# A change to a kernel

A Trainium2 kernel in raw Bass. Each change is traced through the code before it is run; then its result is given, and at the end why.

## The inputs

From the reference program:

~~~python
kernel_name = 'mk_cond_resid_d4_seqx_r2_0bb943'
~~~

The reference program's inputs, by name, type and shape:

~~~text
x: float32 [8, 512, 512]
fside_BxSxS_0: float32 [8, 512, 512]
itok_B_18_1004: int32 [8]
itok_B_0_5: int32 [8]
itok_B_0_8: int32 [8]
itok_B_0_3: int32 [8]
L0_cond_Wq: float32 [512, 512]
L0_cond_bq: float32 [512]
L0_cond_Wk: float32 [512, 512]
L0_cond_bk: float32 [512]
L0_cond_Wv: float32 [512, 512]
L0_cond_bv: float32 [512]
L0_cond_Wo: float32 [512, 512]
L0_cond_bo: float32 [512]
L0_cond_b_prev: float32 [1, 1, 512]
L0_cond_b_self: float32 [1, 1, 512]
L1_cond_braak_embed: float32 [6, 512]
L2_cond_W1: float32 [10, 512, 128]
L2_cond_b1: float32 [10, 128]
L2_cond_W2: float32 [10, 128, 512]
L2_cond_b2: float32 [10, 512]
L2_cond_gamma: float32 [10, 512]
L2_cond_beta: float32 [10, 512]
L3_cond_lora_A: float32 [4, 16, 512]
L3_cond_lora_B: float32 [4, 512, 16]
L3_cond_lang_embed: float32 [4, 512]
~~~

## The kernel

This version passes the check below. Parts that the changes do not touch are left out, as marked.

~~~python
from contextlib import ExitStack
import numpy as np
import concourse.bass as bass
from concourse import mybir
F32 = mybir.dt.float32
F16 = mybir.dt.float16
I32 = mybir.dt.int32
ALU = mybir.AluOpType
ACT = mybir.ActivationFunctionType
AX_X = mybir.AxisListType.X
B, S, D = 8, 512, 512
H, DH = 16, 32
P = 128
NT = S // P
ND = D // P
NG, NJ = H // 4, 4
NSTEP = NG * NT
STAGES, LANGS, A, RLANGS, RANK = 6, 10, 128, 4, 16
SCALE = 1.0 / float(DH) ** 0.5
EPS = 1e-5
WS = 64.0
# ... lines 22 to 36 left out
def order_mid(tail, head):
# ... lines 38 to 50 left out
    for g in range(1, NG):
        slots += parts(("K", g)) + parts(("Q", g)) + parts(("KS", g))
# ... lines 53 to 55 left out
    opens = [slots.index(("Q", g)) + OPEN[g] for g in range(NG)]
    maxima = [("SMAX", g, u, v) for g in range(NG) for u in range(2 * NT) for v in range(2)]
    out, later = [], {}
    f16_at = slots.index(("KS", NG - 1)) + F16_AFTER
    for n in range(NT):
        later[f16_at + 4 * n] = [] if tail else [("F16", n)]
    rows = sums = False
    for i, step in enumerate(slots):
# ... lines 64 to 73 left out
        if rows and not sums and i >= late and not adapters:
            out.append(("SROW",))
            sums = True
        if step[0] in ("K", "Q"):
            later.setdefault(i + 1, []).append(("HALF",) + step)
        if step[0] == "KS":
# ... lines 80 to 82 left out
    assert rows and i >= max(later)
    return out + [a for a in adapters if a] + ([] if sums else [("SROW",)])
# ... lines 85 to 91 stand in the diff
ORDER_L1 = ([("WOP", 1), ("WOP", 2), ("WO", 0), ("WO", 1), ("WOP", 3), ("X1T", 0), ("X1T", 1), ("WO", 2),
             ("WO", 3), ("S1", 0), ("X1T", 2), ("S1", 1), ("X1T", 3), ("P1T", 0), ("S1", 2),
             ("P1T", 1), ("PV1", 0), ("S1", 3), ("P1T", 2), ("PV1", 1), ("P1T", 3), ("PV1", 2), ("PV1", 3)])
def home_banks():
    home = {}
    n = m = 0
    for step in order_mid(False, True):
        if step[0] in ("Q", "K", "KS", "VS", "V"):
# ... lines 100 to 108 left out
    for t in range(NT):
        home.update({("WO", t): (4, 6)[t // 2], ("X1T", t): t % 2, ("P1T", t): t % 2, ("S1", t): 2 + t % 2,
                     ("PV1", t): (4, 6)[t % 2], ("NIN", t): (4, 6)[t % 2], ("IN", NT + t): 2 + t % 2})
# ... lines 112 to 121 left out
def order_last():
    norm = {t: [("NORM", t, n) for n in range(NORM_PIECES)] for t in (0, 2)}
    cut = ORDER_L1.index(("PV1", 1)) + 1
# ... lines 125 to 132 left out
def plan_banks():
    home = home_banks()
    where, count = {}, {k: int(k == 2) for k in (0, 1, 2, 3, 4, 6)}
    def give(step, b, k=None):
        if step in home:
            k = home[step] if k is None else k
            where[step, b] = (k, count[k])
            count[k] += 1
    for n in range(NT):
        give(("NIN", n), -1)
    for step in order_mid(False, True):
        give(step, 0)
    for i in range(B):
        for step in order_attention():
# ... lines 147 to 157 left out
def build_program(nc, x, f, len_, stage_, lang_, rlang_, Wq, bq, Wk, bk, Wv, bv, Wo, bo, b_prev, b_self,
                  embed, W1, b1, W2, b2, gamma, beta, lora_A, lora_B, lang_embed, out):
    ctx = ExitStack()
    with ctx:
        def sb(name, shape, dt=F32):
            return ctx.enter_context(nc.sbuf_tensor(name, shape, dt))
        def sem(name):
            return ctx.enter_context(nc.semaphore(name))
        ident = sb("ident", [P, P])
        w_hi = sb("w_hi", [P, 4, ND, D], F16)
        w_lo = sb("w_lo", [P, 4, ND, D], F16)
        ones = sb("ones", [P, 1])
        vecs = sb("vecs", [20, P])
        cols = sb("cols", [P, 20])
        vec16 = sb("vec16", [P, ND, 2, 2], F16)
# ... lines 173 to 178 stand in the diff
        tiles_in = sb("tiles_in", [P, NT, D])
        xT = sb("xT", [P, 2, ND, S], F16)
        fT = sb("fT", [P, 2, ND, S], F16)
        split16 = sb("split16", [P, 2, NT, 2, D], F16)
        qk32 = sb("qk32", [P, 3, S])
        half = sb("half", [P, 2, 4, S], F16)
        prod = sb("prod", [P, S])
        KQ = sb("KQ", [P, NJ, NG, 2, S], F16)
        V = sb("V", [P, NT, D])
# ... lines 188 to 192 left out
        x1 = sb("x1", [P, NT, D])
        ecol = sb("ecol", [P, NT + ND * LR])
        q1 = sb("q1", [P, 2, D])
        q1T = sb("q1T", [P, 2, 2, ND, P], F16)
# ... lines 197 to 201 left out
        y = sb("y", [P, 2, D])
        st = sb("st", [P, 2, 8])
        lowT = sb("lowT", [P, 2, P])
        w1 = sb("w1", [P, ND, A])
        w2 = sb("w2", [P, D])
        b1c = sb("b1c", [P, 1])
        b2r = sb("b2r", [P, D])
        gr = sb("gr", [P, D])
        br = sb("br", [P, D])
        small = sb("small", [LR, D])
        smallb = sb("smallb", [P, ND, RANK])
        smallb4 = sb("smallb4", [P, ND, ND, LR])
        erow = sb("erow", [NT, P])
        lowB = sb("lowB", [P, D])
# ... lines 216 to 226 left out
        head_rows32 = t2[0:NROWS, :].rearrange("p (g n) -> p g n", g=NG)
        W_ORDER = (1, 0, 2, 3)
# ... lines 229 to 234 stand in the diff
        lone = {k: ctx.enter_context(nc.psum_tensor(f"bank{k}", [P, 512], F32)) for k in range(4)}
        pair = {k: ctx.enter_context(nc.psum_tensor(f"banks{k}", [P, 2, 512], F32)) for k in (4, 6)}
# ... lines 237 to 240 left out
        def bank(step, b=0):
            k = place(step, b)[0]
            return lone[k] if k < 4 else pair[k]
# ... lines 244 to 252 left out
        def wait_full(eng, step, b):
            k, c = place(step, b)
            eng.wait_ge(full[k], c + 1)
# ... lines 256 to 258 left out
        def done(step, b=0):
            return full[place(step, b)[0]]
        def read(step, b=0):
            return free[place(step, b)[0]]
        vec_in = sem("vec_in")
        bo_in = sem("bo_in")
# ... lines 265 to 271 stand in the diff
        sel_ready = sem("sel_ready")
        rows_ready = sem("rows_ready")
        stack_rows = sem("stack_rows")
        w_hi_done = sem("w_hi_done")
        w_lo_done = sem("w_lo_done")
        sums_done = sem("sums_done")
        bias_full = sem("bias_full")
        bias_done = sem("bias_done")
# ... lines 280 to 282 left out
        tile_in = [sem(f"tile_in{n}") for n in range(NT)]
        in_hi = sem("in_hi")
        x_hi = sem("x_hi")
        x_lo = sem("x_lo")
        xt_in = sem("xt_in")
        ft_in = sem("ft_in")
        f_hi = sem("f_hi")
        f_lo = sem("f_lo")
# ... lines 291 to 337 left out
        def hi_lo(eng, out_ap, left, right, first=True, last=True, part=None):
            pairs = [(l[lh], r[rh]) for l, r in zip(left, right) for lh, rh in ((0, 0), (1, 0), (0, 1))]
            each = len(pairs) // PARTS
            at = range(len(pairs)) if part is None else range(part * each, (part + 1) * each)
# ... lines 342 to 346 left out
        def _(eng):
# ... lines 348 to 368 left out
            def split(high, low, src, high_done, count, low_done):
                eng.tensor_tensor(high, src, ones[:, 0:1].to_broadcast([P, S]), ALU.mult).then_inc(high_done, 1)
                eng.wait_ge(high_done, count)
                eng.tensor_tensor(low, src, high, ALU.subtract).then_inc(low_done, 1)
            def mid(tail, head, i, order=None):
                b = i + 1 if tail else i
                for step in order or order_mid(tail, head):
# ... lines 376 to 382 stand in the diff
                        if g >= 2:
                            eng.wait_ge(stacked[g - 2], b * DMAS_PER_STACK + DMAS_PER_STACK)
                        elif tail:
                            eng.wait_ge(stacked[NG - 2 + g], i * DMAS_PER_STACK + DMAS_PER_STACK)
                        hi = 0 if k else 2
                        split(half[:, g % 2, hi, :], half[:, g % 2, hi + 1, :], qk32[:, 2 if k else g % 2, :],
                              qk_hi, b * 2 * NG + 2 * g + 2 - k, qk_lo)
                    elif step[0] == "X2T":
# ... lines 391 to 398 left out
                        eng.tensor_tensor(xb[:, t % 2, :], x1[:, t, :], b2r[:, :], ALU.add).then_inc(xb_done, 1)
                    elif step[0] == "NORM" and step[2] == 0:
                        for t in (step[1], step[1] + 1):
                            wait_full(eng, ("X2T", t), i)
                            eng.wait_ge(xb_done, i * NT + t + 1)
                            eng.tensor_tensor(x1[:, t, :], x1[:, t, :], br[:, :], ALU.add).then_inc(xg_done, 1)
                    elif step[0] == "SCALE":
                        t = step[1]
                        eng.wait_ge(normed, i * NT + t + 1)
                        eng.tensor_tensor(y[:, t % 2, :], y[:, t % 2, :], gr[:, :], ALU.mult).then_inc(scaled, 1)
                        eng.wait_ge(scaled, i * NT + t + 1)
                        eng.wait_ge(xg_done, i * NT + t + 1)
                        eng.tensor_tensor(x1[:, t, :], y[:, t % 2, :], x1[:, t, :], ALU.add).then_inc(x3_done, 1)
            def split_x(i):
                b = i + 1
# ... lines 414 to 420 stand in the diff
                b = i + 1
# ... lines 422 to 428 stand in the diff
                eng.wait_ge(x_in, i * 16 + 16)
                for t in range(NT):
                    eng.tensor_tensor(x1[:, t, :], x1[:, t, :], bo_rows[:, :], ALU.add).then_inc(x_bo, 1)
# ... lines 432 to 438 left out
            add_bo(B - 1)
# ... lines 440 to 448 stand in the diff
                if isinstance(b, int):
# ... lines 450 to 452 left out
                eng.dma_start(tiles_in[:, t, :], rows).then_inc(tile_in[t], 16)
# ... lines 454 to 457 left out
            def mid(tail, head, i, order=None):
                b = i + 1 if tail else i
                for step in order or order_mid(tail, head):
                    if step[0] == "HALF":
                        g, k = step[2], int(step[1] == "K")
                        if g == 0 and k:
                            row = mask_dram[bass.ds(b, 1), :] if tail else mask_dram[b:b + 1, :]
                            if tail:
# ... lines 466 to 471 left out
                        if not k:
                            eng.wait_ge(qk_lo, b * 2 * NG + 2 * g + 2)
                            for r, parts in enumerate((slice(0, 3, 2), slice(1, 3), slice(0, 4, 3))):
# ... lines 475 to 490 left out
            def params(i):
# ... lines 492 to 507 left out
                for dst, src in ((b2r, b2), (gr, gamma), (br, beta)):
                    eng.dma_start(dst[:, :], src[bass.ds(lang, 1), :].to_broadcast([P, D])).then_inc(par_in, 16)
            def language_row(i):
                rlang = eng.value_load(idx[0:1, bass.ds(i + 2 * B, 1)], min_val=0, max_val=RLANGS - 1)
                wait_read(eng, ("PREPB",), i)
# ... lines 513 to 522 stand in the diff
                                        split16[:, b % 2, n, :, :].rearrange("p h n -> p (h n)")).then_inc(landed, 16)
            def turn_tiles(i):
                b = i + 1
                wait_full(eng, ("WO", NT - 1), i)
                for n in range(NT):
                    eng.wait_ge(x_lo, i * NT + n + 1)
                    turn(xT, n, b, xt_in)
                wait_full(eng, ("S1", NT - 1), i)
                for n in range(NT):
                    eng.wait_ge(f_lo, b * NT + n + 1)
                    turn(fT, n, b, ft_in)
            def prefetch(i):
                for t in range(NT):
                    eng.wait_ge(f_lo, i * NT + t + 1)
# ... lines 537 to 550 stand in the diff
            for i in range(B - 1):
                params(i)
                prefetch(i)
                language_row(i)
                load_f(i)
# ... lines 556 to 558 left out
            language_row(B - 1)
            mid(True, False, B - 1, [step for step in order_last() if step in ADAPTER_STEPS])
# ... lines 561 to 571 stand in the diff
                wait_full(eng, step, b)
                eng.activation(big_t[:, 0, :, n * P:(n + 1) * P], tile_of(step, b).rearrange("p (t n) -> p t n", t=ND),
                               ACT.Copy).then_inc(in_hi, 1)
            def mid(tail, head, i, order=None):
                b = i + 1 if tail else i
                for step in order or order_mid(tail, head):
# ... lines 578 to 588 stand in the diff
                            eng.wait_ge(qk_lo, b * 2 * NG - 1)
                        elif not k and g >= 2:
                            eng.wait_ge(qk_lo, b * 2 * NG + 2 * g - 2)
                            wait_read(eng, ("KS", g - 2), b)
                        elif not k and tail:
                            eng.wait_ge(qk_lo, i * 2 * NG + 2 * NG - 2 + 2 * g)
                            wait_read(eng, ("KS", NG - 2 + g), i)
                        eng.activation(qk32[:, 2 if k else g % 2, :], bank(step, b)[:, :], ACT.Identity,
# ... lines 597 to 603 stand in the diff
                                       ).then_inc(read(step, i), 1)
                    elif kind == "V":
                        wait_full(eng, step, b)
                        eng.activation(V[:, step[1], :], bank(step, i)[:, :], ACT.Copy, scale=1.0 / WS
# ... lines 608 to 615 left out
                    elif kind == "NEG":
                        wait_full(eng, ("SELF", NG - 1), b)
                        if tail:
                            eng.wait_ge(norms_done, b)
                        for t in range(NT):
                            op = eng.activation(self2[:, 0, t * P:(t + 1) * P], lone[3][t * DH:t * DH + H, 0:P],
                                                ACT.Copy, scale=-1.0)
# ... lines 623 to 626 left out
                    elif kind == "X2T":
                        t = step[1]
                        wait_full(eng, step, i)
                        eng.activation(x2T[:, t % 2, :], bank(step, i)[:, :], ACT.Copy).then_inc(read(step, i), 1)
# ... lines 631 to 648 left out
            def attention(i):
# ... lines 650 to 660 left out
                eng.activation(lowB[:, :], lone[2][:, :], ACT.Copy).then_inc(read(("PREPB",)), 1)
                wait_full(eng, ("PREPA",), i)
                eng.activation(ecol[:, :], lone[3][:, 0:NT + ND * LR], ACT.Copy).then_inc(read(("PREPA",)), 1)
            def layer1(i, head, order=ORDER_L1):
                for step in order:
                    kind = step[0]
                    t = step[-1]
                    if kind == "X1T":
                        wait_full(eng, step, i)
                        eng.activation(q1T[:, t % 2, 0, :, :], bank(step, i)[:, :].rearrange("p (t n) -> p t n", t=ND),
                                       ACT.Copy).then_inc(q1_hi, 1)
# ... lines 672 to 684 left out
                    elif kind == "P1T":
# ... lines 686 to 688 left out
                        eng.activation(p1T[:, t % 2, 0, :, :], bank(step, i)[:, :].rearrange("p (t n) -> p t n", t=NT),
                                       ACT.Copy, scale=PS).then_inc(p1_hi, 1)
# ... lines 691 to 693 left out
            eng.dma_start(lens_i[:, :], len_.rearrange("(n a) -> n a", a=1)).then_inc(len_in, 16)
            for n, v in enumerate((stage_, lang_, rlang_)):
# ... lines 696 to 702 stand in the diff
                layer1(i, True)
                mid(True, True, i)
# ... lines 705 to 711 left out
        def _(eng):
# ... lines 713 to 716 left out
            for j in range(NJ):
                for g in range(NG):
                    eng.memset(head_cols[DH * j:DH * j + DH, g, NG * j + g:NG * j + g + 1], 1.0 / WS
                               ).then_inc(rows_ready, 1)
            def vectors16():
                both = cols[:, 12:20].rearrange("p (v d) -> p d v", v=2)
# ... lines 723 to 725 left out
                eng.tensor_tensor(vec16[:, :, 1, :], both, vec16[:, :, 0, :], ALU.subtract).then_inc(vec_lo, 1)
            eng.wait_ge(full[2], 1)
            eng.tensor_copy(cols[:, :], lone[2][:, 0:20]).then_inc(free[2], 1)
            vectors16()
            def mask_and_rows():
                eng.wait_ge(len_in, 16)
                eng.tensor_copy(lens_f[:, :], lens_i[:, :]).then_inc(len_cast, 1)
                eng.wait_ge(len_cast, 1)
# ... lines 734 to 770 stand in the diff
                eng.wait_ge(in_hi, high_count)
                eng.tensor_tensor(big_t[:, 1, :, at], tile_of(step, b).rearrange("p (t n) -> p t n", t=ND),
                                  big_t[:, 0, :, at], ALU.subtract).then_inc(read(step), 1)
            def add_values(step, i):
# ... lines 775 to 778 left out
                eng.scalar_tensor_tensor(out=x1[:, t, :], in0=tile_of(step, i), scalar=rrec[:, t:t + 1],
                                         in1=x1[:, t, :], op0=ALU.mult, op1=ALU.add).then_inc(read(step, i), 1)
            def norm_piece(t, piece, i):
# ... lines 782 to 785 left out
                for n in range(piece * each, min(piece * each + each, NEWTON)):
# ... lines 787 to 790 left out
                    if n == 0:
                        op = eng.tensor_scalar(var, st[:, :, 2], 1.0 / D, EPS, ALU.mult, ALU.add)
                    elif n == 1:
                        op = eng.tensor_scalar(c_int, si[:, :, 3], 1, None, ALU.logical_shift_right)
                    elif n == 2:
                        op = eng.tensor_scalar(r_int, c_int, -1, 0x5F3759DF, ALU.mult, ALU.add)
                    elif n % 4 == 3:
                        op = eng.tensor_tensor(c, r, r, ALU.mult)
                    elif n % 4 == 0:
                        op = eng.tensor_tensor(c, c, var, ALU.mult)
                    elif n % 4 == 1:
                        op = eng.tensor_scalar(c, c, -0.5, 1.5, ALU.mult, ALU.add)
                    else:
                        op = eng.tensor_tensor(r, r, c, ALU.mult)
                    op.then_inc(newton, 1)
                if piece == NORM_PIECES - 1:
                    eng.wait_ge(newton, base + NEWTON)
                    for n in range(2):
                        eng.tensor_scalar(y[:, n, :], y[:, n, :], st[:, n, 1:2], st[:, n, 4:5], ALU.add, ALU.mult
                                          ).then_inc(normed, 1)
            def mid(tail, head, i, order=None):
                b = i + 1 if tail else i
                for step in order or order_mid(tail, head):
                    kind = step[0]
# ... lines 815 to 833 stand in the diff
                            wait_full(eng, ("SELF", NG - 1), i)
# ... lines 835 to 840 stand in the diff
                        h = NG * (2 * q + v) + g
                        wait_full(eng, step, b)
                        eng.tensor_reduce(nmx[:, t, h:h + 1], bank(step, i)[:, v, :], AX_X, ALU.max, negate=True
                                          ).then_inc(max_done, 1)
                    elif kind == "MROW":
                        wait_full(eng, step, b)
                        wait_read(eng, ("SELF", NG - 1), b)
                        if tail:
# ... lines 849 to 852 left out
                        eng.tensor_tensor(self2[:, 1, :], shift[:, :], bank(step, i)[0:H, 0, :], ALU.subtract
                                          ).then_inc(read(step, i), 1)
                        eng.tensor_tensor(self2[:, 0, :], shift[:, :], self2[:, 0, :], ALU.subtract
                                          ).then_inc(self_diff, 2)
                    elif kind == "SROW":
                        wait_full(eng, step, b)
                        eng.wait_ge(self_exp, b + 1)
                        eng.tensor_tensor(norms[:, 0, :], bank(step, i)[0:H, 0, :], self2[:, 1, :], ALU.mult
                                          ).then_inc(read(step, i), 1)
                        wait_read(eng, step, b)
                        eng.tensor_tensor(norms[:, 0, :], norms[:, 0, :], self2[:, 0, :], ALU.add).then_inc(den, 1)
                        eng.wait_ge(den, b * 2 + 1)
                        eng.reciprocal(norms[:, 0, :], norms[:, 0, :]).then_inc(den, 1)
                        if tail:
                            eng.wait_ge(stored, b * NT * 16)
                        eng.wait_ge(den, b * 2 + 2)
                        eng.tensor_tensor(norms[:, 1, :], norms[:, 0, :], self2[:, 0, :], ALU.mult
                                          ).then_inc(norms_done, 1)
                        eng.wait_ge(norms_done, b + 1)
                        eng.tensor_scalar(norms16[0:H, :, :], norms[:, :, :], RS, None, ALU.mult).then_inc(norms_hi, 1)
# ... lines 873 to 906 left out
            def finish_group(g, i):
# ... lines 908 to 913 left out
                eng.tensor_tensor(t2[:, :], t1[:, :], vsT[:, g, :], ALU.add).then_inc(att_f32, 1)
                eng.wait_ge(att_f32, i * NG + g + 1)
                eng.tensor_scalar(aT[:, 0, g, :], t2[:, :], cols[:, 8 + g:9 + g], None, ALU.add).then_inc(att_hi, 1)
                eng.wait_ge(att_hi, i * NG + g + 1)
                eng.scalar_tensor_tensor(out=aT[:, 1, g, :], in0=t2[:, :], scalar=cols[:, 8 + g:9 + g],
                                         in1=aT[:, 0, g, :], op0=ALU.add, op1=ALU.subtract).then_inc(att_lo, 1)
# ... lines 920 to 929 left out
            def layer1(i, head, order=ORDER_L1):
                for step in order:
                    kind, t = step[0], step[-1]
                    if kind == "WO":
                        eng.wait_ge(x_bo, i * NT + t + 1)
                        wait_full(eng, step, i)
                        eng.scalar_tensor_tensor(out=x1[:, t, :], in0=bank(step, i)[:, t % 2, :], scalar=1.0 / WS,
                                                 in1=x1[:, t, :], op0=ALU.mult, op1=ALU.add
                                                 ).then_inc(read(step, i), 1)
                    elif kind == "X1T":
                        eng.wait_ge(q1_hi, i * NT + t + 1)
                        eng.tensor_tensor(q1T[:, t % 2, 1, :, :], bank(step, i)[:, :].rearrange("p (t n) -> p t n", t=ND),
                                          q1T[:, t % 2, 0, :, :], ALU.subtract).then_inc(read(step, i), 1)
# ... lines 943 to 948 left out
                    elif kind == "P1T":
                        wait_read(eng, ("S1", t), i)
                        eng.tensor_scalar(rrec[:, t:t + 1], rsum[:, t % 2:t % 2 + 1], PS, None, ALU.mult
# ... lines 952 to 955 left out
                        eng.scalar_tensor_tensor(out=p1T[:, t % 2, 1, :, :],
                                                 in0=bank(step, i)[:, :].rearrange("p (t n) -> p t n", t=NT), scalar=PS,
                                                 in1=p1T[:, t % 2, 0, :, :], op0=ALU.mult, op1=ALU.subtract
                                                 ).then_inc(read(step, i), 1)
                    elif kind == "PV1":
# ... lines 961 to 967 stand in the diff
                layer1(i, True)
# ... lines 969 to 976 left out
        def _(eng):
# ... lines 978 to 989 stand in the diff
                    for d in range(ND):
                        mm = eng.matmul(col[:, 0:m], w_lo[:, w, d, at], vec16[:, d, 0, 0:m], start=False,
                                        stop=(d == ND - 1), skip_group_check=True)
                mm.then_inc(bias_full, 1)
            def weights(w, d, n):
                at = slice(n * P, (n + 1) * P)
                return w_hi[:, w, d, at], w_lo[:, w, d, at]
            def transpose4(step, src, b):
                for d in range(4):
                    mm = eng.transpose(tile_of(step, b)[:, d * P:(d + 1) * P], src[:, d * P:(d + 1) * P], ident[:, :])
                mm.then_inc(done(step, b), 1)
            def weigh_values(step, i):
                t = step[1]
                if t == 0:
                    eng.wait_ge(f_lo, i * NT + NT)
                wait_read(eng, ("P1T", t), i)
                wait_free(eng, step, i)
                hi_lo(eng, tile_of(step, i), [(p1T[:, t % 2, 0, k, :], p1T[:, t % 2, 1, k, :]) for k in range(NT)],
                      [(split16[:, i % 2, k, 0, :], split16[:, i % 2, k, 1, :]) for k in range(NT)]).then_inc(done(step, i), 1)
            def project(step, part, b, first=False):
# ... lines 1010 to 1022 stand in the diff
                            wait_read(eng, ("NIN", NT - 1), -1)
                        else:
                            eng.wait_ge(xt_in, b * NT * 16)
                    if step == ("Q", 0):
                        if first:
                            wait_read(eng, ("IN", 2 * NT - 2), b)
                            wait_read(eng, ("IN", 2 * NT - 1), b)
# ... lines 1030 to 1032 left out
                if kind == "V":
                    at = slice(g * P, (g + 1) * P)
                    left = [(xT[:, 0, d, at], xT[:, 1, d, at]) for d in range(ND)]
                    right = [(w_hi[:, 2, d, :], w_lo[:, 2, d, :]) for d in range(ND)]
                else:
                    src = xT if kind == "K" else fT
                    left = [weights({"Q": 0, "K": 1, "KS": 1, "VS": 2}[kind], d, g) for d in range(ND)]
                    right = [(src[:, 0, d, :], src[:, 1, d, :]) for d in range(ND)]
                return hi_lo(eng, bank(step, b)[:, :], left, right, part=part)
            def mid(tail, head, i, order=None):
                b = i + 1 if tail else i
                for step in order or order_mid(tail, head):
# ... lines 1045 to 1059 stand in the diff
                            eng.wait_ge(rows_ready, 4 + H)
                        if g == 0:
                            wait_free(eng, step, b)
                        wait_read(eng, ("KS", g), b)
                        for t in range(NT):
                            mm = eng.matmul(lone[3][t * DH:t * DH + H, 0:P], head_cols[:, g, :],
                                            prod[:, t * P:(t + 1) * P], start=(g == 0), stop=(g == NG - 1),
                                            skip_group_check=True)
                        mm.then_inc(done(step, i), 1)
                    elif kind == "SMAX":
                        _, g, u, v = step
                        t, q = divmod(u, 2)
                        j = 2 * q + v
                        if u == v == 0:
# ... lines 1074 to 1079 stand in the diff
                            wait_half_free(eng, step, b)
                        eng.matmul(bank(step, i)[:, v, :], KQ[0:SHIFT_ROW, j, g, 1, t * P:(t + 1) * P],
# ... lines 1082 to 1100 left out
                    elif kind == "HID":
# ... lines 1102 to 1105 left out
                        for d in range(ND):
                            mm = eng.matmul(bank(step, i)[:, 0:P], w1[:, d, :], x2T[:, t % 2, d * P:(d + 1) * P],
                                            start=(d == 0), stop=(d == ND - 1))
# ... lines 1109 to 1164 left out
            def small_tables(i):
                eng.wait_ge(copied, i * ND + ND)
# ... lines 1167 to 1190 left out
            def next_x(step, i):
                n = step[1]
                eng.wait_ge(tile_in[n], i * 32 + 48)
                wait_free(eng, step, i)
                transpose4(step, tiles_in[:, n, :], i)
            def layer1(i, head, order=ORDER_L1):
                for step in order:
                    kind, t = step[0], step[-1]
                    if kind == "WOP":
                        at = slice(t * P, (t + 1) * P)
# ... lines 1201 to 1206 left out
                    elif kind == "WO":
                        g, at = NG - 1, slice(t * P, (t + 1) * P)
                        if t == 0:
                            eng.wait_ge(att_lo, i * NG + NG)
                        hi_lo(eng, bank(step, i)[:, t % 2, :], [(aT[:, 0, g, at], aT[:, 1, g, at])],
                              [(w_hi[:, 3, g, :], w_lo[:, 3, g, :])], first=False).then_inc(done(step, i), 1)
# ... lines 1213 to 1216 left out
                    elif kind == "S1":
                        wait_read(eng, ("X1T", t), i)
                        wait_free(eng, step, i)
                        hi_lo(eng, bank(step, i)[:, :],
                              [(q1T[:, t % 2, 0, d, :], q1T[:, t % 2, 1, d, :]) for d in range(ND)],
                              [(fT[:, 0, d, :], fT[:, 1, d, :]) for d in range(ND)]).then_inc(done(step, i), 1)
# ... lines 1223 to 1266 left out
~~~

## The check

Each version is built for the chip and then run in the instruction-level simulator with its race detector on. The run must end, and the outputs must be finite and agree with the reference within bounds. A version can fail by a data race, a semaphore race, a deadlock, NaN or inf, wrong values, a read of memory that it has not written, or a refusal by the build. The simulator fills memory that was never written with NaN and refuses most reads of bytes that still belong to an earlier tile. The race detector takes semaphore waits and drains, with what follows from them, as order. Queue order serves between TensorE's matmuls and transposes, except in the row-tile case below; on another engine it does not order a compute instruction's write after an earlier compute instruction's read, whatever the distance. It also counts as data races, when nothing orders them, two engines on one PSUM bank and 32-partition quadrant, reads included; two matmuls from different row tiles of one tiling mode into one bank and quadrant; and two Pool instructions in which different Q7 cores both read or both write the same 16 partitions, the cores being counted from each operand's start partition. A wait on an engine's compute instruction covers its earlier compute instructions. Most reads of SBUF or PSUM bytes last written under another tensor's name are refused, padding included.

## Change 1, to the kernel above

~~~diff
--- before.py
+++ after.py
@@ -85,7 +85,8 @@
 OPEN = (32, 26, 26, 26)
 F16_AFTER = 12
 PARTS = 6
-WEIGHTS_AT = (("K", 0), ("Q", 1), ("K", 2))
+WEIGHTS_AT = {("IN", 5): (1, 0), ("IN", 7): (0, 1), ("K", 0): (1, 1), ("Q", 1): (2, 1), ("K", 2): (3, 1)}
+PIECES = {(0, 0): 1, (1, 0): 2, (0, 1): 4, (1, 1): 6, (2, 1): 8, (3, 1): 10}
 NORMS_AT = (5, 7, 8, 9)
 NEWTON = 15
 NORM_PIECES = 6
@@ -173,6 +174,7 @@
         bias_q = sb("bias_q", [P, NG])
         bias_k = sb("bias_k", [P, NG])
         bias_ks = sb("bias_ks", [P, NG])
+        bias_sums = sb("bias_sums", [P, 4 * NG])
         bo_rows = sb("bo_rows", [P, D])
         head_cols = sb("head_cols", [P, NG, H])
         head_rows = sb("head_rows", [NROWS, NG, P], F16)
@@ -229,6 +231,7 @@
         x2T, xb, x3T, junk = big[:, 0, 0:2], big[:, 0, 2:4], big[:, 1, 0:2], big[:, 1, 2:4]
         stage32 = [big[:, n].rearrange("p a n -> p (a n)").rearrange("p (a n) -> p a n", a=ND) for n in range(2)]
         stage32 += [x1, V]
+        f_rows = split16[:, 1].rearrange("p t h n -> p t (h n)").bitcast(F32)
         kpos = t1[0:B, :]
         mask16 = vsT[0:B, 0, 0:S // 2].bitcast(F16)
         mask_dram = nc.dram_tensor("mask_rows", (B, S), F16, kind="Internal").ap()
@@ -265,7 +268,8 @@
         idx_in = sem("idx_in")
         len_in = sem("len_in")
         w_in = [sem(f"w_in{n}") for n in range(4)]
-        W_HALVES = 2
+        w0_in = [sem(f"w0_in{n}") for n in range(2)]
+        f0_in = [sem(f"f0_in{n}") for n in range(NT)]
         vec_hi = sem("vec_hi")
         vec_lo = sem("vec_lo")
         consts = sem("consts")
@@ -376,7 +380,7 @@
                     if step[0] == "F16":
                         n = step[1]
                         wait_full(eng, ("IN", NT + n), b)
-                        split(split16[:, 0, n, 0, :], split16[:, 0, n, 1, :], tiles_in[:, n, :], f_hi, n + 1, f_lo)
+                        split(split16[:, 0, n, 0, :], split16[:, 0, n, 1, :], f_rows[:, n, :], f_hi, n + 1, f_lo)
                     elif step[0] == "HALF":
                         g, k = step[2], int(step[1] == "K")
                         wait_read(eng, step[1:], b)
@@ -414,7 +418,7 @@
                 if i >= 1:
                     wait_full(eng, ("PV1", NT - 1), i - 1)
                 for n in range(NT):
-                    eng.wait_ge(tile_in[n], b * 32 + 16)
+                    eng.wait_ge(tile_in[n], b * 32)
                     split(split16[:, b % 2, n, 0, :], split16[:, b % 2, n, 1, :], tiles_in[:, n, :],
                           x_hi, i * NT + n + 1, x_lo)
             def split_f(i):
@@ -422,7 +426,7 @@
                 for n in range(NT):
                     if n == 0:
                         eng.wait_ge(xt_in, i * NT * 16 + NT * 16)
-                    eng.wait_ge(tile_in[n], b * 32 + 32)
+                    eng.wait_ge(tile_in[n], b * 32 + 16)
                     split(split16[:, b % 2, n, 0, :], split16[:, b % 2, n, 1, :], tiles_in[:, n, :],
                           f_hi, b * NT + n + 1, f_lo)
             def add_bo(i):
@@ -440,9 +444,10 @@
             mid(True, False, B - 1, [step for step in order_last() if step in ADAPTER_STEPS])
         @block.sync
         def _(eng):
-            def load_weight(n):
-                w = (Wk, Wq, Wv, Wo)[n]
-                eng.dma_start(stage32[n][:, :, :], w.rearrange("(t p) n -> p t n", p=P)).then_inc(w_in[n], 16)
+            def load_weight(n, part):
+                w, at = (Wk, Wq, Wv, Wo)[n], slice(part * P if n < 2 else 0, D if part else P)
+                eng.dma_start(stage32[n][:, :, at], w[:, at].rearrange("(t p) n -> p t n", p=P)
+                              ).then_inc(w_in[n] if part else w0_in[n], 16)
             def load_tile(n, b):
                 src = x if n < NT else f
                 t = n % NT
@@ -513,10 +518,7 @@
                 eng.dma_start(lowB[RANK:RANK + 1, :], lang_embed[bass.ds(rlang, 1), :]).then_inc(emb_in, 16)
             def load_f(i):
                 for n in range(NT):
-                    if i < 0:
-                        wait_full(eng, ("NIN", n), i)
-                    else:
-                        eng.wait_ge(x_lo, i * NT + n + 1)
+                    eng.wait_ge(x_lo, i * NT + n + 1)
                     load_tile(n + NT, i + 1)
             def turn(big_t, n, b, landed):
                 eng.dma_start_transpose(big_t[:, :, :, n * P:(n + 1) * P].rearrange("p h d n -> p (h d) n"),
@@ -537,14 +539,15 @@
                     load_tile(t, i + 1)
             for t in range(NT):
                 load_tile(t, 0)
-            load_weight(0)
-            load_f(-1)
-            load_weight(1)
+            load_weight(0, 0)
+            for n in range(NT):
+                eng.dma_start(f_rows[:, n, :], f[0, n * P:(n + 1) * P, :]).then_inc(f0_in[n], 16)
+            load_weight(1, 0)
+            for n in range(4):
+                load_weight(n, 1)
             eng.wait_ge(mask_made, 1)
             eng.dma_start(mask_dram, mask16).then_inc(mask_out, 16)
             eng.dma_start(bo_rows[:, :], bo.rearrange("(a n) -> a n", a=1).to_broadcast([P, D])).then_inc(bo_in, 16)
-            for n in (2, 3):
-                load_weight(n)
             eng.wait_ge(mask_out, 16)
             eng.wait_ge(idx_in, 48)
             mid(False, True, 0)
@@ -561,11 +564,16 @@
             eng.wait_ge(stored, B * NT * 16)
         @block.scalar
         def _(eng):
-            def weight_high(n):
-                eng.wait_ge(w_in[n], 16)
-                for d in range(0, ND, ND // W_HALVES):
-                    at = slice(d, d + ND // W_HALVES)
-                    eng.activation(w_hi[:, W_ORDER[n], at, :], stage32[n][:, at, :], ACT.Copy, scale=WS
+            def weight_high(n, part):
+                if part:
+                    eng.wait_ge(w_in[n], 16)
+                    for m in range(2):
+                        d, at = slice(2 * m, 2 * m + 2), slice(P if n < 2 else 0, D)
+                        eng.activation(w_hi[:, W_ORDER[n], d, at], stage32[n][:, d, at], ACT.Copy, scale=WS
+                                       ).then_inc(w_hi_done, 1)
+                else:
+                    eng.wait_ge(w0_in[n], 16)
+                    eng.activation(w_hi[:, W_ORDER[n], :, 0:P], stage32[n][:, :, 0:P], ACT.Copy, scale=WS
                                    ).then_inc(w_hi_done, 1)
             def take_high(step, b, big_t):
                 n = step[1] % NT
@@ -578,11 +586,13 @@
                     kind = step[0]
                     if kind == "IN":
                         take_high(step, b, fT)
+                        if step in WEIGHTS_AT:
+                            weight_high(*WEIGHTS_AT[step])
                     elif kind in ("Q", "K"):
                         g, k = step[1], int(kind == "K")
                         wait_full(eng, step, b)
-                        if not tail and g == 0:
-                            eng.wait_ge(bias_done, 2 if k else 3)
+                        if not tail and g <= 1:
+                            eng.wait_ge(bias_done, 3 * g + (2 if k else 3))
                         if k and g >= 1:
                             eng.wait_ge(qk_lo, b * 2 * NG + 2 * g - 1)
                         elif k and tail:
@@ -597,7 +607,7 @@
                                        bias=(bias_k if k else bias_q)[:, g:g + 1],
                                        scale=1.0 / WS if k else SCALE / WS).then_inc(read(step, b), 1)
                         if not tail and step in WEIGHTS_AT:
-                            weight_high(WEIGHTS_AT.index(step) + 1)
+                            weight_high(*WEIGHTS_AT[step])
                     elif kind == "VS":
                         wait_full(eng, step, b)
                         eng.activation(vsT[:, step[1], :], bank(step, i)[:, :], ACT.Copy, scale=1.0 / WS
@@ -696,7 +706,8 @@
                 eng.dma_start(idx[:, n * B:(n + 1) * B], v.rearrange("(a n) -> a n", a=1)).then_inc(idx_in, 16)
             for n in range(NT):
                 take_high(("NIN", n), -1, xT)
-            weight_high(0)
+                if n == 1:
+                    weight_high(0, 0)
             mid(False, True, 0)
             for i in range(B - 1):
                 attention(i)
@@ -734,37 +745,46 @@
                 eng.wait_ge(sel_ready, 2 + 2 * NG)
                 eng.tensor_scalar(mask16, kpos, lens_f[:, 0:1], -BIG, ALU.is_ge, ALU.mult).then_inc(mask_made, 1)
                 eng.tensor_copy(head_rows[:, :, :], head_rows32[:, :, :]).then_inc(rows_ready, 1)
-            def weight_low(n):
-                for m in range(W_HALVES):
-                    at = slice(m * ND // W_HALVES, (m + 1) * ND // W_HALVES)
-                    eng.wait_ge(w_hi_done, W_HALVES * n + m + 1)
-                    eng.scalar_tensor_tensor(out=w_lo[:, W_ORDER[n], at, :], in0=stage32[n][:, at, :], scalar=WS,
-                                             in1=w_hi[:, W_ORDER[n], at, :], op0=ALU.mult, op1=ALU.subtract
+            def weight_low(n, part):
+                count = PIECES[n, part]
+                if part:
+                    for m in range(2):
+                        d, at = slice(2 * m, 2 * m + 2), slice(P if n < 2 else 0, D)
+                        eng.wait_ge(w_hi_done, count - 1 + m)
+                        eng.scalar_tensor_tensor(out=w_lo[:, W_ORDER[n], d, at], in0=stage32[n][:, d, at], scalar=WS,
+                                                 in1=w_hi[:, W_ORDER[n], d, at], op0=ALU.mult, op1=ALU.subtract
+                                                 ).then_inc(w_lo_done, 1)
+                else:
+                    eng.wait_ge(w_hi_done, count)
+                    eng.scalar_tensor_tensor(out=w_lo[:, W_ORDER[n], :, 0:P], in0=stage32[n][:, :, 0:P], scalar=WS,
+                                             in1=w_hi[:, W_ORDER[n], :, 0:P], op0=ALU.mult, op1=ALU.subtract
                                              ).then_inc(w_lo_done, 1)
-            sums = prod[:, 0:4 * NG].rearrange("p (n g) -> p n g", n=4)
-            def halves(n):
-                return pair[4 + 2 * n][:, 0, 0:2 * (2 - n) * NG].rearrange("p (g h v) -> p h v g", g=NG, h=2)
-            def biases_k():
-                of = halves(0)
-                eng.wait_ge(bias_full, 1)
-                eng.scalar_tensor_tensor(out=sums[:, 0, :], in0=of[:, 0, 1, :], scalar=1.0 / WS, in1=cols[:, 4:8],
+            sums = bias_sums[:, :].rearrange("p (n g) -> p n g", n=4)
+            def halves(n, rest):
+                return pair[4 + 2 * n][:, rest, 0:2 * (2 - n) * NG].rearrange("p (g h v) -> p h v g", g=NG, h=2)
+            def biases_k(rest):
+                of, at = halves(0, rest), slice(rest, NG if rest else 1)
+                own = slice(4 + rest, 8 if rest else 5)
+                eng.wait_ge(bias_full, 2 * rest + 1)
+                eng.scalar_tensor_tensor(out=sums[:, 0, at], in0=of[:, 0, 1, at], scalar=1.0 / WS, in1=cols[:, own],
                                          op0=ALU.mult, op1=ALU.add).then_inc(sums_done, 1)
-                eng.scalar_tensor_tensor(out=sums[:, 1, :], in0=cols[:, 4:8], scalar=WS, in1=of[:, 0, 0, :],
+                eng.scalar_tensor_tensor(out=sums[:, 1, at], in0=cols[:, own], scalar=WS, in1=of[:, 0, 0, at],
                                          op0=ALU.mult, op1=ALU.add).then_inc(sums_done, 1)
-                eng.wait_ge(sums_done, 2)
-                eng.scalar_tensor_tensor(out=bias_k[:, :], in0=of[:, 1, 1, :], scalar=1.0 / WS, in1=sums[:, 0, :],
+                eng.wait_ge(sums_done, 4 * rest + 2)
+                eng.scalar_tensor_tensor(out=bias_k[:, at], in0=of[:, 1, 1, at], scalar=1.0 / WS, in1=sums[:, 0, at],
                                          op0=ALU.mult, op1=ALU.add).then_inc(bias_done, 1)
-                eng.tensor_tensor(bias_ks[:, :], of[:, 1, 0, :], sums[:, 1, :], ALU.add).then_inc(bias_done, 1)
-            def biases_q():
-                of = halves(1)
-                eng.wait_ge(bias_full, 2)
-                eng.scalar_tensor_tensor(out=sums[:, 2, :], in0=of[:, 0, 0, :], scalar=1.0 / WS, in1=cols[:, 0:4],
+                eng.tensor_tensor(bias_ks[:, at], of[:, 1, 0, at], sums[:, 1, at], ALU.add).then_inc(bias_done, 1)
+            def biases_q(rest):
+                of, at = halves(1, rest), slice(rest, NG if rest else 1)
+                own = slice(rest, 4 if rest else 1)
+                eng.wait_ge(bias_full, 2 * rest + 2)
+                eng.scalar_tensor_tensor(out=sums[:, 2, at], in0=of[:, 0, 0, at], scalar=1.0 / WS, in1=cols[:, own],
                                          op0=ALU.mult, op1=ALU.add).then_inc(sums_done, 1)
-                eng.wait_ge(sums_done, 3)
-                eng.scalar_tensor_tensor(out=sums[:, 3, :], in0=of[:, 1, 0, :], scalar=1.0 / WS, in1=sums[:, 2, :],
+                eng.wait_ge(sums_done, 4 * rest + 3)
+                eng.scalar_tensor_tensor(out=sums[:, 3, at], in0=of[:, 1, 0, at], scalar=1.0 / WS, in1=sums[:, 2, at],
                                          op0=ALU.mult, op1=ALU.add).then_inc(sums_done, 1)
-                eng.wait_ge(sums_done, 4)
-                eng.tensor_scalar(bias_q[:, :], sums[:, 3, :], SCALE, None, ALU.mult).then_inc(bias_done, 1)
+                eng.wait_ge(sums_done, 4 * rest + 4)
+                eng.tensor_scalar(bias_q[:, at], sums[:, 3, at], SCALE, None, ALU.mult).then_inc(bias_done, 1)
             def take_low(step, b, big_t, high_count):
                 n = step[1] % NT
                 at = slice(n * P, (n + 1) * P)
@@ -815,19 +835,21 @@
                     if kind == "IN":
                         take_low(step, b, fT, step[1] + 1)
                     if not tail and step in WEIGHTS_AT:
-                        n = WEIGHTS_AT.index(step) + 1
-                        if n == 1:
-                            biases_k()
-                        weight_low(n)
-                        if n == 1:
-                            biases_q()
+                        if step == ("K", 0):
+                            biases_k(0)
+                        weight_low(*WEIGHTS_AT[step])
+                        if step == ("IN", 5):
                             mask_and_rows()
+                        if step == ("K", 0):
+                            biases_q(0)
                     if kind == "PV1":
                         add_values(step, i)
                     elif kind == "KS":
                         g = step[1]
                         wait_full(eng, step, b)
                         wait_read(eng, ("Q", g), b)
+                        if not tail and g == 1:
+                            eng.wait_ge(bias_done, 6)
                         if g >= 1:
                             wait_full(eng, ("SELF", g - 1), b)
                         elif tail:
@@ -835,6 +857,9 @@
                         eng.scalar_tensor_tensor(out=prod[:, :], in0=bank(step, i)[:, :], scalar=bias_ks[:, g:g + 1],
                                                  in1=qk32[:, g % 2, :], op0=ALU.add, op1=ALU.mult
                                                  ).then_inc(read(step, i), 1)
+                        if not tail and g == 0:
+                            biases_k(1)
+                            biases_q(1)
                     elif kind == "SMAX":
                         _, g, u, v = step
                         t, q = divmod(u, 2)
@@ -961,7 +986,8 @@
                         add_values(step, i)
             for n in range(NT):
                 take_low(("NIN", n), -1, xT, n + 1)
-            weight_low(0)
+                if n == 1:
+                    weight_low(0, 0)
             mid(False, True, 0)
             for i in range(B - 1):
                 attention(i)
@@ -978,12 +1004,12 @@
             eng.wait_ge(sel_ready, 1)
             eng.wait_ge(vec_in, 5 * 16)
             eng.transpose(lone[2][:, 0:20], vecs[:, :], ident[0:20, 0:20]).then_inc(full[2], 1)
-            def vector_cols(n):
+            def vector_cols(n, rest):
                 m = 2 - n
                 w = W_ORDER[n]
-                for g in range(NG):
+                for g in range(rest, NG if rest else 1):
                     at = slice(g * P, (g + 1) * P)
-                    col = pair[4 + 2 * n][:, 0, 2 * m * g:2 * m * g + 2 * m]
+                    col = pair[4 + 2 * n][:, rest, 2 * m * g:2 * m * g + 2 * m]
                     for d in range(ND):
                         eng.matmul(col, w_hi[:, w, d, at], vec16[:, d, 0:2, 0:m], start=(d == 0), stop=False,
                                    skip_group_check=True)
@@ -1010,13 +1036,17 @@
                 kind, g = step
                 if part == 0:
                     if first and step == ("VS", 0):
-                        eng.wait_ge(w_lo_done, 4 * W_HALVES)
+                        eng.wait_ge(w_lo_done, PIECES[3, 1])
                     if first and step == ("K", 0):
                         eng.wait_ge(vec_lo, 1)
-                        eng.wait_ge(w_lo_done, W_HALVES)
+                        eng.wait_ge(w_lo_done, PIECES[0, 0])
                     if first and step == ("Q", 0):
-                        eng.wait_ge(w_lo_done, 2 * W_HALVES)
-                        vector_cols(1)
+                        eng.wait_ge(w_lo_done, PIECES[1, 0])
+                    if first and step == ("K", 1):
+                        eng.wait_ge(w_lo_done, PIECES[0, 1])
+                        vector_cols(0, 1)
+                        eng.wait_ge(w_lo_done, PIECES[1, 1])
+                        vector_cols(1, 1)
                     if step == ("K", 0):
                         if first:
                             wait_read(eng, ("NIN", NT - 2), -1)
@@ -1045,15 +1075,15 @@
                     kind = step[0]
                     if kind == "IN":
                         n = step[1] - NT
-                        eng.wait_ge(tile_in[n], b * 32 + 32)
+                        eng.wait_ge(f0_in[n], 16)
                         wait_free(eng, step, b)
-                        transpose4(step, tiles_in[:, n, :], i)
+                        transpose4(step, f_rows[:, n, :], i)
                     elif kind == "PART":
                         project(step[2], step[1], b, not tail)
                     elif kind in ("Q", "K", "KS", "VS", "V"):
                         project(step, PARTS - 1, b, not tail).then_inc(done(step, b), 1)
-                        if not tail and step == ("K", 0):
-                            vector_cols(0)
+                        if not tail and step in (("K", 0), ("Q", 0)):
+                            vector_cols(int(step[0] == "Q"), 0)
                     elif kind == "SELF":
                         g = step[1]
                         if g == 0 and not tail:
@@ -1074,6 +1104,8 @@
                             eng.wait_ge(stacked[g], b * DMAS_PER_STACK + DMAS_PER_STACK)
                             if g == 0:
                                 eng.wait_ge(mask_in, b * 16 + 16)
+                                if not tail:
+                                    eng.wait_ge(bias_done, 6)
                         if g == 0 and u < 2 and v == 0:
                             wait_free(eng, step, b)
                         else:
~~~

### Trace

1. The diff, hunk by hunk.
 - `WEIGHTS_AT` becomes a dict keyed by step, and `PIECES` gives cumulative counts.
 - `bias_sums` [P,16] F32 is new. `f_rows` is an F32 view of `split16[:, 1]`.
 - Semaphores `w0_in` and `f0_in` are new, and `W_HALVES` is gone.
 - GpSimd F16 reads `f_rows`. The `tile_in` waits in `split_x` and `split_f` drop by 16.
 - Sync: weights 0 and 1 load in two column pieces, f of batch 0 goes to `f_rows`, and weights 2 and 3 load before the mask.
 - Scalar: weight pieces are cast at NIN 1, IN 5, IN 7, K 0, Q 1 and K 2. `bias_done` waits cover g 0 and 1.
 - Vector: `weight_low` and both bias functions are split, and `mask_and_rows` moves to IN 5. KS 0 is followed by the `rest` biases.
 - TensorE: `vector_cols(n, rest)`, new `w_lo_done` waits, IN from `f_rows`, and a `bias_done` 6 wait before the first SMAX.

2. Weight slices. `load_weight(0,0)` covers columns 0:128 and `load_weight(0,1)` covers 128:512; the same holds for n=1. For n=2 and 3, part 1 gives 0:512. All columns of all four weights arrive. The second DMA writes bytes disjoint from those Scalar reads after `w0_in`. The later casts wait for `w_in[n]` 16, one DMA per semaphore.

3. `w_hi_done` increments in Scalar order: (0,0) gives 1, (1,0) gives 2, (0,1) gives 3 and 4, (1,1) gives 5 and 6, (2,1) gives 7 and 8, (3,1) gives 9 and 10. Vector waits `count` for part 0 and `count - 1 + m` for part 1: 1; 2; 3,4; 5,6; 7,8; 9,10. `w_lo_done` follows the same numbers. This needs IN 5, IN 7, K 0, Q 1, K 2 in that order. The head of `order_mid` is left out, so IN 7 before the closing K 0 step is taken from the counts.

4. TensorE weight reads. K 0 reads `w_hi[:, 1, d, 0:128]` after `w_lo_done` 1. Q 0 reads `w[:, 0, d, 0:128]` after 2. KS 0 uses K's first columns, already covered. K 1 part 0 waits for 4 and then 6, so all of K and Q is present before any g≥1 use. VS 0 waits for 10. Does K 1 always meet part 0? `PARTS` is 6, so part 0 is a PART step reaching `project(step[2], step[1], ...)`, and the closing step is part 5. The wait is met.

5. Bias columns. `vector_cols(0,0)` loops g over range(0,1) and writes `pair[4][:, 0, 0:4]`; `(1,0)` writes `pair[6][:, 0, 0:2]`. With rest=1, g=1..3 writes `pair[4][:, 1, 4:16]` and `pair[6][:, 1, 2:8]`. `halves(n, rest)` views 0:16 or 0:8 of that half, and `at` picks g 0 or 1..3, so only written columns are read. The Trainium skill page on PSUM says two engines on one bank and quadrant collide. Vector reads bank 4 in `biases_k(0)` while TensorE may write bank 6, 5 or 7: all different banks.

6. Who used banks 4 to 7 before? NIN. K 0 part 0 waits `wait_read` for NIN NT-2 and NT-1, and Vector's NIN reads come after `in_hi`, so both readers are finished. Who uses them next? SMAX g=0, u=v=0 waits `bias_done` 6, and the sixth increment is Vector's last bias op. Reads of banks 4..7 are earlier on Vector, so the wait covers them.

7. Bias counts. `bias_full` runs 1 (K 0), 2 (Q 0), 3, 4 (K 1); waits are `2*rest+1` and `2*rest+2`, matching. `sums_done` in Vector order is 2, 3, 4, then 6, 7, 8; waits are 2, 3, 4 and 6, 7, 8. `bias_done` is 2, 3, 5, 6. Scalar waits K 0: 2, Q 0: 3, K 1: 5, Q 1: 6. KS 0 reads `bias_ks[:, 0:1]` after `wait_read(("Q", 0))`, whose producer waited for 3. KS 1 waits for 6. The rest pieces write columns 1..3, disjoint from KS 0's read. `sums` no longer lies in `prod`, so KS 0's write of `prod` meets no bias temporaries.

8. Can the new waits form a cycle? After KS 0, Vector waits `bias_full` 3, which TensorE gives at K 1 part 0. That needs `w_lo_done` 6, produced by Vector at K 0, before KS 0. The Q 0 read by Scalar needs `bias_done` 3, hence `bias_full` 2 after Q 0, hence `w_lo_done` 2 from IN 5. Vector at K 0 first needs w_hi 5 and 6, which Scalar issues after its K 0 activation, needing `bias_done` 2, which `biases_k(0)` has already given. SELF 0 needs the KS 0 read increment, given before `biases_k(1)`. SMAX 0 opens 32 slots after Q 0, beyond K 1 part 0. No cycle appears.

9. `f_rows` size: `split16[:, 1]` is 4·2·512 halves = 8192 bytes, viewed as 4×512 F32. Row n occupies exactly `split16[:, 1, n]`. The DMA is first writer, `f0_in[n]` guards the TensorE transpose, and F16 waits full of IN, so it follows the DMA too. The bytes stay under one tensor name, and F16 writes `split16[:, 0]`, disjoint.

10. Next writer of those bytes: `split_x(0)` on GpSimd, b=1. Queue order alone would not order a write after its own read in F16. It waits `tile_in[n]` 32; that DMA is x of batch 1, issued by `prefetch(0)` after `f_lo` n+1, the increment of the last op that reads `f_rows[:, n]`. TensorE's read is behind the IN wait in F16. Closed.

11. `tile_in` sums: x0 → 16, x1 → 32, f1 → 48, x2 → 64, f2 → 80, and for batch 7 x7 → 224, f7 → 240. `split_x` with b=1, 2, 7 waits 32, 64, 224; `split_f` waits 48, 80, 240. Is `next_x`, still waiting `i * 32 + 48`, stale? With i=-1 that is 16, x0. `plan_banks` places NIN at -1 only, and later batches turn xT by DMA, so no other i arises. Its caller is left out.

12. x1 over x0 in `tiles_in`: the NIN transposes precede IN on TensorE, F16 waits full IN, and `prefetch(0)` waits `f_lo`. Ordered. IN has no tail form: `take_low` takes a batch-independent count, so the bare `f0_in` wait of 16 is met once.

13. Weights 2 and 3 go to `x1` and `V` earlier than before. No printed line touches those tensors earlier. V is written by Scalar after the V projection, behind `w_lo_done` 10; the wait before x reloads `x1` is left out. `mask_and_rows` at IN 5 waits for `len_in` and `sel_ready`, start-up signals. `bias_sums` adds 64 bytes per partition.

14. No fault is found in the printed lines. The riskiest new access is GpSimd's rewrite of `split16[:, 1, n]` over f rows, closed by `eng.wait_ge(tile_in[n], b * 32)` through `prefetch`'s `f_lo` wait. What remains is the hidden order and hidden waits. The forecast is a pass.

Verdict before the run: it passes the check (chance of passing: 84 in 100).

### Result

The version passed the check. It also gave the right result on a Trainium2 chip.

## Why change 1 passed

A near version failed with a data race:

~~~text
RaceCondition: Single-core race (core 0)
WRITE(prod) without proper synchronization with prior op READ(prod) which is DVE instruction #53, but this WRITE is only synchronized with DVE instructions through #52.
Prior Instruction I-5255 : DVE TensorScalarPtr wait:S[sums_done]>=8 out=[dt.float32@bias_q_set+1:[[4, 128], [1, 3]]] in=[dt.float32@prod_set+13:[[512, 128], [1, 3]], 0.17677669529663687] op0=AluOpType.mult reverse0=False op1=AluOpType.bypass reverse1=False apply_transpose=False is_tensor_scalar_addr=False is_scalar_tensor_tensor=False is_tensor_tensor_scan=False negate_second_output=False  update:S[bias_done]++1
[cut]
~~~

From that version to this one:

~~~diff
--- before.py
+++ after.py
@@ -175,4 +175,5 @@
         bias_k = sb("bias_k", [P, NG])
         bias_ks = sb("bias_ks", [P, NG])
+        bias_sums = sb("bias_sums", [P, 4 * NG])
         bo_rows = sb("bo_rows", [P, D])
         head_cols = sb("head_cols", [P, NG, H])
@@ -759,5 +760,5 @@
                                              in1=w_hi[:, W_ORDER[n], :, 0:P], op0=ALU.mult, op1=ALU.subtract
                                              ).then_inc(w_lo_done, 1)
-            sums = prod[:, 0:4 * NG].rearrange("p (n g) -> p n g", n=4)
+            sums = bias_sums[:, :].rearrange("p (n g) -> p n g", n=4)
             def halves(n, rest):
                 return pair[4 + 2 * n][:, rest, 0:2 * (2 - n) * NG].rearrange("p (g h v) -> p h v g", g=NG, h=2)
@@ -842,7 +843,4 @@
                         if step == ("K", 0):
                             biases_q(0)
-                    if not tail and step == ("KS", 0):
-                        biases_k(1)
-                        biases_q(1)
                     if kind == "PV1":
                         add_values(step, i)
@@ -851,4 +849,6 @@
                         wait_full(eng, step, b)
                         wait_read(eng, ("Q", g), b)
+                        if not tail and g == 1:
+                            eng.wait_ge(bias_done, 6)
                         if g >= 1:
                             wait_full(eng, ("SELF", g - 1), b)
@@ -858,4 +858,7 @@
                                                  in1=qk32[:, g % 2, :], op0=ALU.add, op1=ALU.mult
                                                  ).then_inc(read(step, i), 1)
+                        if not tail and g == 0:
+                            biases_k(1)
+                            biases_q(1)
                     elif kind == "SMAX":
                         _, g, u, v = step
~~~

The easiest place to break was the scratch behind `sums`, read last by `biases_q(1)`. In the near version it was `prod[:, 0:4 * NG]`, and `biases_k(1)` and `biases_q(1)` ran just ahead of the KS 0 operation, which writes all of `prod`.

The message names the read: a multiply by 0.17677669529663687 (SCALE), waiting for `sums_done` 8, reading `prod_set+13` with 3 elements. That is row 3, columns 1 to 3 of `sums`, since 3*4+1 = 13. The write is likely KS 0's `out=prod[:, :]`; the message does not print it. It was synchronized only through DVE #52, and the read is #53.

The deciding rule is the check's own, shown by the message: on a non-TensorE engine, queue order does not order a compute instruction's write after an earlier compute instruction's read.

Here `sums = bias_sums[:, :].rearrange("p (n g) -> p n g", n=4)` removes `prod` from every bias operation, so KS 0 has no such read to follow. Within `bias_sums`, `at` gives column 0 to the first calls and columns 1 to 3 to the later ones, each cell written once, with reads behind `sums_done` 2, 3, 4 and 6, 7, 8. The `rest` calls also now follow KS 0. A version with only one of these two edits was not run.

The trace in hindsight. The forecast was right. Step 7 decided it: "`sums` no longer lies in `prod`".

Step 5 is false in "TensorE may write bank 6, 5 or 7" during `biases_k(0)`. Bank 7 is excluded: `vector_cols(1, 1)` waits for `w_lo_done` 6, given by Vector work after `biases_k(0)`. Bank 5 is excluded too: it is written after KS 0, which waits for Scalar's K 0 read and so for `bias_done` 2; bank 6 stands, so the conclusion holds.

Step 8 is false in saying that `bias_full` 3 needs `w_lo_done` 6. `vector_cols(0, 1)` follows only the wait for `w_lo_done` 4, given at IN 7; it is `bias_full` 4, from `vector_cols(1, 1)`, that needs 6. Vector gives both before KS 0, so there is still no cycle there.

Step 14 ranked the `f_rows` rewrite as riskiest; the near run points to the scratch instead.

Steps 3, 8, 11, 12 and 13 leaned on left-out lines: the step order, the SMAX distance, the caller of `next_x`, the claim that IN has no tail form, and the wait before `x1` reloads. The pass settles these for the simulator, and the chip gave the right result.

To carry over. When a computation is split and its later part moves next to a full write of a tensor whose columns served as its scratch, check each scratch read against that write on the same engine. Under this check, VectorE queue order does not cover a write after a read.
